# A change to a kernel

A Trainium2 kernel in Tile for eight cores. Each change is traced through the code before it is run; then its result is given, and at the end why.

## The inputs

From the reference program:

~~~python
kernel_name = 'mk_flamingo_gated_d1_seqx_r2_4315b5'
~~~

The reference program's inputs, by name, type and shape, before any split over the cores:

~~~text
x: bfloat16 [2, 2048, 512]
ctx_1024: bfloat16 [2, 154, 512]
g_xattn: bfloat16 [1]
g_ffn: bfloat16 [1]
L0_xattn_W_kv: bfloat16 [512, 1024]
L0_xattn_b_kv: bfloat16 [1024]
L0_xattn_W_o: bfloat16 [512, 512]
L0_xattn_b_o: bfloat16 [512]
L0_ffn_router_w: bfloat16 [512, 8]
L0_ffn_router_b: bfloat16 [8]
L0_ffn_w1: bfloat16 [8, 512, 2048]
L0_ffn_b1: bfloat16 [8, 2048]
L0_ffn_w2: bfloat16 [8, 2048, 512]
L0_ffn_b2: bfloat16 [8, 512]
~~~

## The kernel

This version passes the check below.

~~~python
import ml_dtypes
import numpy as np
import concourse.bass as bass
from concourse import mybir
from concourse.ap import dram_disjoint_views
BF = mybir.dt.bfloat16
F16 = mybir.dt.float16
F32 = mybir.dt.float32
I32 = mybir.dt.int32
A = mybir.AluOpType
AF = mybir.ActivationFunctionType
AX = mybir.AxisListType
RG = [list(range(8))]
ALL8 = ("core_a", "core_b", "hbm")
NT = 4
H = 16
KV = 154
KP = 160
NG = 6
K = 1024
THR = [0.0, 2.0**-12, 2.0**-9, 2.0**-7, 0.03125, 0.0625, 0.09375, 0.109375, 0.125,
       0.15625, 0.1875, 0.21875, 0.25, 0.3125, 0.375, 0.5]
TOP = 1.0625
def input_shard_spec():
    return {
        "x": ("core_a", ("core_b", "hbm"), None),
        "ctx_1024": ("core_a", None, None),
        "L0_ffn_w1": (ALL8, None, None),
        "L0_ffn_b1": (ALL8, None),
        "L0_ffn_w2": (ALL8, None, None),
        "L0_ffn_b2": (ALL8, None),
    }
def _consts():
    p = np.arange(128)
    b, s, h, f = {}, {}, {}, {}
    b["ident"] = np.eye(128)
    b["ltri"] = (p[:, None] < p[None, :]).astype(np.float64) - 1.0
    b["ones"] = np.ones((128, 128))
    r = np.arange(32)[:, None]
    s["ktb"] = np.repeat(r == np.arange(16)[None, :], KP, axis=1)
    s["ktc"] = np.repeat(r == np.arange(18)[None, :], 32, axis=1) * (r < 16)
    h["rep32"] = (p[:, None] == (p[None, :] % 32))
    h["e16"] = (p[:, None] // 8 == np.arange(16)[None, :])
    h["iotav"] = np.tile(np.repeat(np.arange(32.0), 32), (128, 1))
    h["val"] = np.arange(32)[None, :] * 128.0 + p[:, None] - 2048.0
    f["ident"] = np.eye(128)
    f["q4"] = (p[:, None] // 32 == np.arange(4)[None, :])
    thr = np.array(THR)
    f["thr0"] = thr[p // 8][:, None]
    f["kp"] = (p // 8)[:, None]
    f["dlo"] = np.tile(np.diff(thr, prepend=0.0), (128, 1))
    wid = np.append(np.diff(thr), TOP - thr[-1]) / 16.0
    f["dw"] = np.tile(np.diff(wid, prepend=0.0), (128, 1))
    packs = []
    for parts, dt in ((b, ml_dtypes.bfloat16), (s, ml_dtypes.bfloat16), (h, np.float16), (f, np.float32)):
        off, o = {}, 0
        for k, v in parts.items():
            off[k] = (o, v.shape[1])
            o += v.shape[1]
        packs.append((np.concatenate([np.asarray(v, np.float64) for v in parts.values()], axis=1).astype(dt), off))
    return packs
def kernel(tc, ins, outs):
    nc = tc.nc
    x, ctx, out = ins["x"], ins["ctx_1024"], outs[0]
    wkv, bkv = ins["L0_xattn_W_kv"], ins["L0_xattn_b_kv"]
    wo, bo = ins["L0_xattn_W_o"], ins["L0_xattn_b_o"]
    rw, rb = ins["L0_ffn_router_w"], ins["L0_ffn_router_b"]
    w1, b1 = ins["L0_ffn_w1"], ins["L0_ffn_b1"]
    w2, b2 = ins["L0_ffn_w2"], ins["L0_ffn_b2"]
    (cbd, cbo), (csd, cso), (chd, cho), (cfd, cfo) = _consts()
    cbdr = nc.inline_tensor(cbd, name="kcb")
    csdr = nc.inline_tensor(csd, name="kcs")
    chdr = nc.inline_tensor(chd, name="kch")
    cfdr = nc.inline_tensor(cfd, name="kcf")
    with tc.manual_schedule(), tc.sbuf_pool(name="sb", bufs=1) as sb, tc.sbuf_pool(name="wk", bufs=2) as wk, \
            tc.psum_pool(name="pp", bufs=1) as pp, \
            tc.tile_pool(name="dr", bufs=1, space=bass.MemoryType.DRAM) as dp:
        def ps(shape, tag, dt=F32, bufs=2):
            return pp.tile(shape, dt, name=tag, bufs=bufs)
        cx = sb.tile([128, 2, 512], BF, name="cx")
        xs = sb.tile([128, NT, 512], BF, name="xs", tag="xs")
        wkvs = sb.tile([128, 4, 1024], BF, name="wkvs", tag="wkvs")
        idb = sb.tile([128, 128], BF, name="idb")
        ktb = sb.tile([128, 16, KP], BF, name="ktb")
        ktc = sb.tile([128, NG, 96], BF, name="ktc")
        bkz = sb.tile([128, 1024], BF, name="bkz")
        boz = sb.tile([128, 512], BF, name="boz")
        b2z = sb.tile([128, 512], BF, name="b2z")
        rbz = sb.tile([128, 8], BF, name="rbz")
        gx = sb.tile([128, 2], BF, name="gx")
        zt = sb.tile([128, 1024], BF, name="zt")
        one = sb.tile([128, 160], BF, name="one")
        nc.vector.memset(bkz[:], 0)
        nc.vector.memset(zt[:], 0)
        nc.vector.memset(one[:], 1.0)
        warm = sb.tile([1, 1], F32, name="warm")
        nc.vector.memset(warm[:], 0)
        nc.vector.memset(ktb[0:96, :, :], 0)
        nc.vector.memset(ktc[0:96, :, :], 0)
        nc.gpsimd.memset(rbz[:], 0)
        nc.gpsimd.memset(boz[:], 0)
        xv = x.rearrange("b (t p) d -> p (b t) d", p=128)
        nc.sync.dma_start(out=cx[:, 0, :], in_=ctx[0, 0:128, :])
        nc.sync.dma_start(out=xs[:], in_=xv)
        for c in range(4):
            nc.sync.dma_start(out=wkvs[:, c, :], in_=wkv[128 * c:128 * c + 128, :])
        nc.scalar.dma_start(out=cx[0:26, 1, :], in_=ctx[0, 128:154, :])
        nc.scalar.dma_start(out=idb[:], in_=cbdr[:, 0:128])
        nc.scalar.dma_start(out=bkz[0:1, :], in_=bkv.rearrange("(o f) -> o f", o=1))
        nc.scalar.dma_start(out=ktb[96:128, :, :], in_=csdr[:, 0:16 * KP].rearrange("p (h k) -> p h k", k=KP))
        nc.scalar.dma_start(out=ktc[96:128, :, :], in_=csdr[:, 16 * KP:].rearrange("p (g k) -> p g k", k=96))
        nc.scalar.activation(warm[:], warm[:], AF.Exp)
        nc.gpsimd.dma_start(out=gx[:, 0:1], in_=ins["g_xattn"].rearrange("(o f) -> o f", o=1).to_broadcast([128, 1]))
        nc.gpsimd.dma_start(out=gx[:, 1:2], in_=ins["g_ffn"].rearrange("(o f) -> o f", o=1).to_broadcast([128, 1]))
        nc.gpsimd.dma_start(out=boz[0:1, :], in_=bo.rearrange("(o f) -> o f", o=1))
        nc.gpsimd.dma_start(out=rbz[0:1, :], in_=rb.rearrange("(o f) -> o f", o=1))
        wos = sb.tile([128, 4, 512], BF, name="wos")
        nc.sync.dma_start(out=wos[:], in_=wo.rearrange("(c p) n -> p c n", p=128))
        rws = sb.tile([128, 4, 8], BF, name="rws")
        with nc.allow_non_contiguous_dma(reason="small"):
            nc.sync.dma_start(out=rws[:], in_=rw.rearrange("(c p) n -> p c n", p=128))
        cf = sb.tile([128, cfd.shape[1]], F32, name="cf")
        nc.sync.dma_start(out=cf[:], in_=cfdr[:, :])
        cb = sb.tile([128, 256], BF, name="cb")
        nc.sync.dma_start(out=cb[:], in_=cbdr[:, 128:384])
        ch = sb.tile([128, chd.shape[1]], F16, name="ch")
        nc.sync.dma_start(out=ch[:], in_=chdr[:, :])
        b1r = sb.tile([16, 128], BF, name="b1r")
        nc.sync.dma_start(out=b1r[:], in_=b1[0].rearrange("(c p) -> c p", p=128))
        nc.gpsimd.memset(b2z[:], 0)
        nc.sync.dma_start(out=b2z[0:1, :], in_=b2[:, :])
        w1s = sb.tile([128, 4, 2048], BF, name="w1s", tag="w1s")
        nc.sync.dma_start(out=w1s[:], in_=w1[0].rearrange("(c p) n -> p c n", p=128))
        w2s = sb.tile([128, 16, 512], BF, name="w2s")
        nc.sync.dma_start(out=w2s[:], in_=w2[0].rearrange("(c p) n -> p c n", p=128))
        ybuf = [dp.tile([4096, 256], BF, name=f"ybuf{h}") for h in range(2)]
        xall = dp.tile([4096, 512], BF, name="xall")
        for h in range(2):
            for q in range(4):
                nc.sync.dma_start(out=ybuf[h][1024 * q:1024 * q + 1024, :].rearrange("(a p e) d -> p a (e d)", p=128, a=2),
                                  in_=zt[:].unsqueeze(1).to_broadcast([128, 2, 1024]))
        ltri, ones = cb[:, 0:128], cb[:, 128:256]
        def cH(k, rows=128):
            o, n = cho[k]
            return ch[0:rows, o:o + n]
        def c32(k, rows=128):
            o, n = cfo[k]
            return cf[0:rows, o:o + n]
        half = sb.tile([128, 1], F32, name="half")
        mrow = [sb.tile([128, 128], BF, name=f"mrow{i}") for i in range(2)]
        va0 = sb.tile([128, 16, 33], BF, name="va0")
        va1 = sb.tile([96, NG, 3, 33], BF, name="va1")
        xT = sb.tile([128, NT, NG, 128], BF, name="xT")
        nc.gpsimd.memset(half[:], -0.5)
        for m in mrow:
            nc.gpsimd.memset(m[:], 0)
        nc.gpsimd.memset(va0[:, :, 32:33], 1.0)
        nc.gpsimd.memset(va1[:], 0)
        for j in range(3):
            nc.gpsimd.memset(va1[32 * j:32 * j + 26, :, j, 32:33], 1.0)
        def ln_stats(src, name):
            st = wk.tile([128, 6], F32, name=name + "st")
            nc.vector.bn_stats(out=st[:], in_=src)
            mv = wk.tile([128, 2], F32, name=name + "mv")
            nc.vector.bn_aggr(out=mv[:], in_=st[:])
            rs = wk.tile([128, 1], F32, name=name + "rs")
            ve = wk.tile([128, 1], F32, name=name + "ve")
            nc.vector.tensor_scalar(out=ve[:], in0=mv[:, 1:2], scalar1=1e-5, scalar2=None, op0=A.add)
            nc.gpsimd.tensor_tensor(out=rs[:], in0=ve[:], in1=half[:], op=A.pow)
            return mv, rs
        def ln_apply(dst, src, mv, rs):
            nc.vector.tensor_scalar(out=dst, in0=src, scalar1=mv[:, 0:1], scalar2=rs[:, 0:1],
                                    op0=A.subtract, op1=A.mult)
        live = {}
        xn1 = sb.tile([128, NT, 96 * NG], BF, name="xn1")
        nc.gpsimd.memset(xn1[:, :, 512:], 0)
        def ln1(i):
            ln_apply(xn1[:, i, 0:512], xs[:, i, :], *live["l1", i])
        def ln1_stats(i):
            live["l1", i] = ln_stats(xs[:, i, :], f"l1{i}")
        def ln1_rows(i):
            t = ps([96, NG, 128], "tp", BF)
            for g in range(NG):
                nc.tensor.transpose(t[:, g, :], xn1[:, i, 96 * g:96 * g + 96], idb[:])
            nc.scalar.copy(xT[0:96, i, :, :], t[:])
        def spin(n):
            wp = ps([128, 512], "wo", bufs=1)
            for k in range(n):
                nc.tensor.matmul(wp[:], zt[:, 0:128], zt[:, 0:512], start=True, stop=True)
        spin(6)
        tg = sb.tile([128, 2], F32, name="tg")
        nc.scalar.activation(tg[:], gx[:], AF.Tanh)
        wk4 = wkvs[:].rearrange("p c (h t d) -> p c h t d", h=16, t=2)
        bk4 = bkz[:].rearrange("p (h t d) -> p h t d", h=16, t=2)
        wks = sb.tile([128, 4, 16, 32], BF, name="wks", tag="wks")
        bks = sb.tile([128, 16, 32], BF, name="bks")
        cxT = sb.tile([128, 4, KP], BF, name="cxT")
        cxr = sb.tile([128, 4, 3, 32], BF, name="cxr")
        tcx = ps([128, 4, KP], "st", BF)
        for c in range(4):
            nc.tensor.transpose(tcx[:, c, 0:128], cx[:, 0, 128 * c:128 * c + 128], idb[:])
            nc.tensor.transpose(tcx[:, c, 128:154], cx[0:26, 1, 128 * c:128 * c + 128], idb[0:26, 0:26])
        nc.scalar.copy(cxT[:, :, 0:KV], tcx[:, :, 0:KV])
        nc.scalar.copy(cxT[:, :, KV:KP], tcx[:, :, 0:KP - KV])
        ln1_stats(0)
        nc.vector.tensor_copy(cxr[:], cxT[:, :, 128:160].unsqueeze(2).to_broadcast([128, 4, 3, 32]))
        nc.vector.tensor_copy(bks[:], bk4[:, :, 0, :])
        ln1_stats(1)
        bop = ps([128, 512], "st")
        nc.tensor.matmul(bop[:], one[:, 0:128], boz[:], start=True, stop=True)
        bog = sb.tile([128, 512], F32, name="bog")
        nc.scalar.mul(bog[:], bop[:], tg[:, 0:1])
        spin(6)
        ln1(0)
        ln1_rows(0)
        nc.vector.tensor_copy(wks[:, 0], wk4[:, 0, :, 0, :])
        nc.vector.tensor_copy(wks[:, 1], wk4[:, 1, :, 0, :])
        ln1(1)
        ln1_rows(1)
        nc.vector.tensor_copy(wks[:, 2], wk4[:, 2, :, 0, :])
        nc.vector.tensor_copy(wks[:, 3], wk4[:, 3, :, 0, :])
        x1 = sb.tile([128, NT, 512], F32, name="x1")
        def pre_residual(i):
            nc.gpsimd.tensor_tensor(out=x1[:, i, :], in0=xs[:, i, :], in1=bog[:], op=A.add)
        spin(2)
        wkf, bkf = wks[:].rearrange("p c h d -> p c (h d)"), bks[:].rearrange("p h d -> p (h d)")
        isq = float(1.0 / np.sqrt(32.0))
        for q in range(2):
            kp = ps([96, 3, KP], "mx")
            for gg in range(3):
                g = 3 * q + gg
                w = 96 if g < 5 else 32
                for c in range(4):
                    nc.tensor.matmul(kp[0:w, gg, :], wkf[:, c, 96 * g:96 * g + w], cxT[:, c, :], start=c == 0, stop=False)
                nc.tensor.matmul(kp[0:w, gg, :], bkf[:, 96 * g:96 * g + w], one[:], start=False, stop=True)
            for j in range(3):
                r = slice(32 * j, 32 * j + 32)
                n = 3 if q == 0 or j == 0 else 2
                h0 = 9 * q + j
                dst = ktb[r, h0:min(16, h0 + 3 * n):3, :]
                if q == 1:
                    nc.vector.tensor_scalar(out=dst, in0=kp[r, 0:n, :], scalar1=isq, scalar2=None, op0=A.mult)
                else:
                    nc.scalar.mul(dst, kp[r, 0:n, :], isq)
        vp = ps([128, 512], "st")
        for c in range(4):
            nc.tensor.matmul(vp[:], cxT[:, c, 0:128], wk4[:, c, :, 1, :], start=c == 0, stop=False)
        nc.tensor.matmul(vp[:], one[:, 0:128], bk4[:, :, 1, :], start=False, stop=True)
        vr = ps([96, 512], "st")
        for c in range(4):
            nc.tensor.matmul(vr[:], cxr[:, c].rearrange("p r k -> p (r k)"), wk4[:, c, :, 1, :], start=c == 0, stop=False)
        nc.tensor.matmul(vr[:], one[:, 0:96], bk4[:, :, 1, :], start=False, stop=True)
        nc.scalar.copy(va0[:, :, 0:32], vp[:].rearrange("p (h d) -> p h d", d=32))
        vr3 = vr[:].rearrange("p (h d) -> p h d", d=32)
        for j in range(3):
            r = slice(32 * j, 32 * j + 26)
            n = 6 if j == 0 else 5
            nc.scalar.copy(va1[r, 0:n, j, 0:32], vr3[r, j:min(16, j + 3 * n):3, :])
        for j in range(3):
            r = slice(32 * j, 32 * j + 32)
            n = 6 if j == 0 else 5
            nc.gpsimd.tensor_copy(ktc[r, 0:n, 32 * j:32 * j + 32], ktb[r, j:min(16, j + 3 * n):3, 128:160])
        xn2 = sb.tile([128, NT, 512], BF, name="xn2")
        scx = sb.tile([128, NT, 16, 8], F32, name="scx")
        def max_mm(i, g):
            n = 3 if g < 5 else 1
            mx = ps([128, 512], "mx")
            nc.tensor.matmul(mx[:, 0:n * KV].rearrange("p (h k) -> p h k", k=KV), xT[0:96, i, g, :],
                             ktb[0:96, 3 * g:3 * g + n, 0:KV], start=True, stop=True)
            live["mx", i, g] = mx
        def max_red(i, g):
            n = 3 if g < 5 else 1
            nc.vector.tensor_reduce(mrow[i % 2][:, 96 + 3 * g:96 + 3 * g + n],
                                    live["mx", i, g][:, 0:n * KV].rearrange("p (h k) -> p h k", k=KV),
                                    axis=AX.X, op=A.max, negate=True)
        def max_rows(i):
            mt = ps([128, 128], "tp", BF)
            nc.tensor.transpose(mt[:], mrow[i % 2][:], idb[:])
            nc.scalar.copy(xT[96:128, i, :, :], mt[96:128, :].unsqueeze(1).to_broadcast([32, NG, 128]))
        def exp_mm(i, k):
            if k < 2:
                g0, n = ((0, 4), (4, 2))[k]
                st = ps([96, 4, 128], "st")
                for g in range(g0, g0 + n):
                    nc.tensor.matmul(st[:, g - g0, :], ktc[:, g, :], xT[:, i, g, :], start=True, stop=True)
            else:
                st = ps([128, 4, 128], "st")
                for j in range(4):
                    h = 4 * (k - 2) + j
                    nc.tensor.matmul(st[:, j, :], ktb[:, h, 0:128], xT[:, i, h // 3, :], start=True, stop=True)
            live["st", i, k] = st
        def exp_act(i, k):
            if k == 0:
                live["a0", i] = wk.tile([128, 16, 128], BF, name="a0")
                live["a1", i] = wk.tile([96, NG, 128], BF, name="a1")
            st = live["st", i, k]
            if k < 2:
                g0, n = ((0, 4), (4, 2))[k]
                nc.scalar.activation(live["a1", i][:, g0:g0 + n, :], st[:, 0:n, :], AF.Exp)
            else:
                nc.scalar.activation(live["a0", i][:, 4 * (k - 2):4 * (k - 2) + 4, :], st[:], AF.Exp)
        def values(i, b):
            a0, a1 = live["a0", i], live["a1", i]
            av = ps([128, 8, 33], "av", bufs=1)
            first = True
            for g in range(NG):
                lo, hi = max(3 * g, 8 * b), min(3 * g + 3, 8 * b + 8, 16)
                if lo < hi:
                    nc.tensor.matmul(av[:, lo - 8 * b:hi - 8 * b, :], a1[:, g, :], va1[:, g, lo - 3 * g:hi - 3 * g, :],
                                     start=first, stop=False, skip_group_check=True)
                    first = False
            for hh in range(8):
                h = 8 * b + hh
                nc.tensor.matmul(av[:, hh, :], a0[:, h, :], va0[:, h, :], start=False, stop=True, skip_group_check=True)
            live["av", i] = av
        def denominators(i, b):
            rd = wk.tile([128, 8], F32, name="rd")
            nc.vector.reciprocal(rd[:], live["av", i][:, :, 32])
            live["rd", i] = rd
        def normalise(i, b):
            if b == 0:
                live["an", i] = wk.tile([128, 512], BF, name="an")
            nc.vector.scalar_tensor_tensor(
                out=live["an", i][:, 256 * b:256 * b + 256].rearrange("p (h d) -> p h d", d=32),
                in0=live["av", i][:, :, 0:32], scalar=tg[:, 0:1],
                in1=live["rd", i][:].unsqueeze(2).to_broadcast([128, 8, 32]), op0=A.mult, op1=A.mult)
        def an_rows(i):
            t = ps([128, 4, 128], "tp", BF)
            for c in range(4):
                nc.tensor.transpose(t[:, c, :], live["an", i][:, 128 * c:128 * c + 128], idb[:])
            live["anT", i] = wk.tile([128, 4, 128], BF, name="anT")
            nc.scalar.copy(live["anT", i][:], t[:])
        def project(i):
            xp = ps([128, 512], "wo", bufs=1)
            for c in range(4):
                nc.tensor.matmul(xp[:], live["anT", i][:, c, :], wos[:, c, :], start=c == 0, stop=c == 3)
            live["xp", i] = xp
        def residual(i):
            sm = wk.tile([128, 1], F32, name="sm")
            nc.vector.scalar_tensor_tensor(out=x1[:, i, :], in0=live["xp", i][:], scalar=1.0, in1=x1[:, i, :],
                                           op0=A.mult, op1=A.add, accum_out=sm[:])
            live["sm", i] = sm
        def mean2(i):
            nmean = wk.tile([128, 1], F32, name="nmean")
            nc.vector.tensor_scalar(out=nmean[:], in0=live["sm", i][:], scalar1=-1.0 / 512, scalar2=None, op0=A.mult)
            live["nm", i] = nmean
        def var2(i):
            sq = wk.tile([128, 512], BF, name="sq", bufs=1)
            ss = wk.tile([128, 1], F32, name="ss")
            nc.scalar.activation(sq[:], x1[:, i, :], AF.Square, bias=live["nm", i][:, 0:1], accum_out=ss[:])
            live["ss", i] = ss
        def rstd2(i):
            ve = wk.tile([128, 1], F32, name="ve2")
            nc.vector.tensor_scalar(out=ve[:], in0=live["ss", i][:], scalar1=1.0 / 512, scalar2=1e-5, op0=A.mult, op1=A.add)
            rs = wk.tile([128, 1], F32, name="rs2")
            nc.gpsimd.tensor_tensor(out=rs[:], in0=ve[:], in1=half[:], op=A.pow)
            live["rs", i] = rs
        def send_tokens(i):
            cc.remote_dma_broadcast_einops(xall[:, :].rearrange("(r i p) f -> r i p f", r=8, i=NT)[:, i], xn2[:, i, :],
                                           remote_sem=cc.sems[i], repeat="R p f -> S R p f")
        def norm2(i):
            nc.vector.tensor_scalar(out=xn2[:, i, :], in0=x1[:, i, :], scalar1=live["nm", i][:, 0:1],
                                    scalar2=live["rs", i][:, 0:1], op0=A.add, op1=A.mult)
            if i < NT - 1:
                send_tokens(i)
        def norm2_rows(i):
            t = ps([128, 4, 128], "tp", BF)
            for c in range(4):
                nc.tensor.transpose(t[:, c, :], xn2[:, i, 128 * c:128 * c + 128], idb[:])
            live["x2T", i] = wk.tile([128, 4, 128], BF, name="x2T")
            nc.scalar.copy(live["x2T", i][:], t[:])
        def route(i):
            lg = ps([128, 8], "tp")
            for c in range(4):
                nc.tensor.matmul(lg[:], live["x2T", i][:, c, :], rws[:, c, :], start=c == 0, stop=False)
            nc.tensor.matmul(lg[:], one[:, 0:128], rbz[:], start=False, stop=True)
            live["lg", i] = lg
        def route_exp(i):
            nm = wk.tile([128, 1], F32, name="nm")
            nc.vector.tensor_reduce(nm[:], live["lg", i][:], axis=AX.X, op=A.max, negate=True)
            live["ex", i], live["se", i] = wk.tile([128, 8], F32, name="ex"), wk.tile([128, 1], F32, name="se")
            nc.scalar.activation(live["ex", i][:], live["lg", i][:], AF.Exp, bias=nm[:, 0:1], accum_out=live["se", i][:])
        def route_recip(i):
            se = live["se", i]
            nc.vector.reciprocal(se[:], se[:])
        def route_scores(i):
            nc.vector.tensor_scalar(out=scx[:, i], in0=live["ex", i][:].unsqueeze(1).to_broadcast([128, 16, 8]),
                                    scalar1=live["se", i][:, 0:1], scalar2=None, op0=A.mult)
        PLAN = {}
        def at(slot, rank, fn, *arg):
            PLAN.setdefault(slot, []).append((rank, fn, arg))
        for k in range(6):
            at(k, 1, max_mm, k)
            at(k + 1, 3, max_red, k)
            at(k + 8, 2, exp_mm, k)
            at(k + 9, 3, exp_act, k)
        at(7, 4, max_rows)
        for b in range(2):
            at(13 + 2 * b, 4, values, b)
            at(14 + 2 * b, 0, denominators, b)
            at(14 + 2 * b, 4, normalise, b)
        at(17, 4, an_rows)
        at(18, 4, project)
        at(19, 4, residual)
        at(20, 0, mean2)
        at(20, 4, var2)
        at(21, 4, rstd2)
        at(22, 4, norm2)
        at(23, 4, norm2_rows)
        at(24, 4, route)
        at(25, 4, route_exp)
        at(26, 0, route_recip)
        at(26, 4, route_scores)
        LATE = {0: [(ln1_stats, 2), (pre_residual, 0)], 1: [(ln1, 2), (ln1_rows, 2)], 3: [(ln1_stats, 3), (pre_residual, 1)],
                4: [(ln1, 3), (ln1_rows, 3)], 7: [(pre_residual, 2)], 12: [(pre_residual, 3)]}
        vb = sb.tile([128, 512], F32, name="vb")
        scT = sb.tile([128, 512], F32, name="scT")
        with tc.collective(replica_groups=RG, shared_outs=[vb[:], xall[:, :]], sems=5) as cc:
            for slot in range(6 * NT + 21):
                todo = [(rank, i, fn, arg) for i in range(NT) for rank, fn, arg in PLAN.get(slot - 6 * i, [])]
                todo += [(3.5, i, fn, ()) for fn, i in LATE.get(slot, [])]
                for rank, i, fn, arg in sorted(todo, key=lambda e: (e[0], e[1])):
                    fn(i, *arg)
            scp = ps([128, 512], "st")
            for i in range(NT):
                nc.tensor.transpose(scp[:, 128 * i:128 * i + 128], scx[:, i].rearrange("p t e -> p (t e)"), c32("ident"))
            nc.vector.tensor_copy(scT[:], scp[:])
            nv = cc.remote_dma_broadcast_einops(vb[:], scT[:], remote_sem=cc.sems[4],
                                                rearrange="R (t S) f -> S (t R) f", sizes={"t": 16, "S": 8})
            send_tokens(NT - 1)
            cc.wait_inc(cc.sems[4], nv, acquire=[vb[:]])
            for i in range(NT):
                cc.wait_inc(cc.sems[i], 16, acquire=[xall[:, :].rearrange("(r i p) f -> r i p f", r=8, i=NT)[:, i]])
        bp = ps([128, 16], "tp", BF)
        nc.tensor.transpose(bp[:], b1r[:], idb[0:16, 0:16])
        b1f = sb.tile([128, 16], F32, name="b1f")
        nc.scalar.copy(b1f[:], bp[:])
        b2p = ps([128, 512], "wo", bufs=1)
        nc.tensor.matmul(b2p[:], one[:, 0:128], b2z[:], start=True, stop=True)
        b2b = sb.tile([128, 512], BF, name="b2b")
        nc.scalar.copy(b2b[:], b2p[:])
        vtp = ps([128, 4, 8], "tp")
        for i in range(NT):
            nc.tensor.transpose(vtp[:, i, :], vb[0:8, 128 * i:128 * i + 128], c32("ident", 8)[:, 0:8])
        vT = sb.tile([128, 8, 4], F32, name="vT")
        nc.scalar.copy(vT[:], vtp[:].rearrange("p i r -> p r i"))
        junk = sb.tile([128, 512], BF, name="junk")
        thr = c32("thr0")
        lo = u = None
        NPASS = 4
        for it in range(NPASS):
            cnt = sb.tile([128, 1], F16, name=f"cnt{it}")
            nc.vector.tensor_scalar(out=junk[:], in0=vb[:], scalar1=thr, scalar2=None, op0=A.is_ge,
                                    op1=A.add, accum_out=cnt[:])
            cp = ps([128, 16], "tp")
            nc.tensor.matmul(cp[:], cnt[:].to_broadcast([128, 128]), cH("e16"), start=True, stop=True)
            ind = sb.tile([128, 16], F32, name=f"ind{it}")
            nlo = sb.tile([128, 1], F32, name=f"lo{it}")
            if it == 0:
                nu = sb.tile([128, 1], F32, name=f"u{it}")
                nc.vector.scalar_tensor_tensor(out=ind[:], in0=cp[:], scalar=float(K), in1=c32("dlo"),
                                               op0=A.is_ge, op1=A.mult, accum_out=nlo[:])
                nc.vector.scalar_tensor_tensor(out=ind[:], in0=cp[:], scalar=float(K), in1=c32("dw"),
                                               op0=A.is_ge, op1=A.mult, accum_out=nu[:])
            else:
                nm1 = sb.tile([128, 1], F32, name=f"nm{it}")
                nc.vector.tensor_scalar(out=ind[:], in0=cp[:], scalar1=float(K), scalar2=-1.0, op0=A.is_ge,
                                        op1=A.add, accum_out=nm1[:])
                nc.vector.scalar_tensor_tensor(out=nlo[:], in0=nm1[:], scalar=u[:, 0:1], in1=lo[:],
                                               op0=A.mult, op1=A.add)
                nu = sb.tile([128, 1], F32, name=f"u{it}")
                if it < NPASS - 1:
                    nc.vector.tensor_scalar(out=nu[:], in0=u[:], scalar1=1.0 / 16, scalar2=None, op0=A.mult)
                else:
                    nu = u
            lo, u = nlo, nu
            if it < NPASS - 1:
                nthr = sb.tile([128, 1], F32, name=f"thr{it}")
                nc.vector.scalar_tensor_tensor(out=nthr[:], in0=c32("kp"), scalar=u[:, 0:1], in1=lo[:],
                                               op0=A.mult, op1=A.add)
                thr = nthr[:, 0:1]
        hi = sb.tile([128, 1], F32, name="hi")
        nc.vector.tensor_tensor(out=hi[:], in0=lo[:], in1=u[:], op=A.add)
        vTf = vT[:].rearrange("p r i -> p (r i)")
        msk = sb.tile([128, 64], BF, name="msk")
        nc.vector.tensor_scalar(out=msk[:, 0:32], in0=vTf, scalar1=hi[:, 0:1], scalar2=None, op0=A.is_ge)
        nc.vector.scalar_tensor_tensor(out=msk[:, 32:64], in0=vTf, scalar=lo[:, 0:1], in1=msk[:, 0:32],
                                       op0=A.is_ge, op1=A.subtract)
        cum = ps([128, 64], "tp")
        nc.tensor.matmul(cum[:], ltri, msk[:], start=True, stop=True)
        tot = ps([128, 64], "tp")
        nc.tensor.matmul(tot[:], ones, msk[:], start=True, stop=True)
        inc = sb.tile([128, 64], F32, name="inc")
        nc.vector.tensor_tensor_scan(out=inc[:], data0=ones[:, 0:64], data1=tot[:], initial=1.0,
                                     op0=A.mult, op1=A.add)
        pos = sb.tile([128, 64], F32, name="pos")
        nc.vector.tensor_tensor(out=pos[:], in0=cum[:], in1=inc[:], op=A.add)
        nc.vector.tensor_tensor(out=pos[:], in0=pos[:], in1=msk[:], op=A.mult)
        slot = sb.tile([128, 32], F32, name="slot")
        nc.vector.tensor_tensor(out=slot[:], in0=pos[:, 0:32], in1=pos[:, 32:64], op=A.add)
        shi = sb.tile([128, 32], F32, name="shi")
        nc.vector.tensor_scalar(out=shi[:], in0=slot[:], scalar1=-16.5, scalar2=1.0 / 32, op0=A.add, op1=A.mult)
        nc.vector.tensor_scalar(out=shi[:], in0=shi[:], scalar1=12582912.0, scalar2=12582912.0,
                                op0=A.add, op1=A.subtract)
        slo = sb.tile([128, 32], F32, name="slo")
        nc.vector.scalar_tensor_tensor(out=slo[:], in0=shi[:], scalar=-32.0, in1=slot[:], op0=A.mult, op1=A.add)
        sl16 = sb.tile([128, 32], F16, name="sl16")
        nc.vector.tensor_scalar(out=sl16[:], in0=slo[:], scalar1=-1.0, scalar2=None, op0=A.add)
        sh16 = sb.tile([128, 32], F16, name="sh16")
        nc.vector.tensor_copy(sh16[:], shi[:])
        ohl = sb.tile([128, 32, 32], F16, name="ohl")
        ohh = sb.tile([128, 32, 32], F16, name="ohh")
        ohv = sb.tile([128, 32, 32], F16, name="ohv")
        iov = cH("iotav").rearrange("p (v c) -> p v c", c=32)
        nc.vector.tensor_tensor(out=ohh[:], in0=iov, in1=sh16[:].unsqueeze(1).to_broadcast([128, 32, 32]), op=A.is_equal)
        nc.vector.tensor_tensor(out=ohv[:], in0=ohh[:], in1=cH("val").unsqueeze(1).to_broadcast([128, 32, 32]), op=A.mult)
        nc.vector.tensor_tensor(out=ohl[:], in0=iov, in1=sl16[:].unsqueeze(1).to_broadcast([128, 32, 32]), op=A.is_equal)
        zp = ps([32, 32], "tp")
        for c in range(32):
            nc.tensor.matmul(zp[:], ohl[:, :, c], ohv[:, :, c], start=c == 0, stop=c == 31)
        zs = sb.tile([32, 32], F16, name="zs")
        nc.vector.tensor_copy(zs[:], zp[:])
        ep = ps([128, 8, 4], "tp")
        nc.tensor.matmul(ep[:].rearrange("p g q -> p (g q)"), cH("rep32", 32), zs[:], start=True, stop=True)
        em = sb.tile([128, 8, 4], F32, name="em")
        nc.vector.tensor_tensor(out=em[:], in0=ep[:], in1=c32("q4").unsqueeze(1).to_broadcast([128, 8, 4]), op=A.mult)
        es = sb.tile([128, 8], F32, name="es")
        nc.vector.tensor_reduce(es[:], em[:], axis=AX.X, op=A.add)
        idx = sb.tile([128, 8], I32, name="idx")
        nc.vector.tensor_scalar(out=idx[:], in0=es[:], scalar1=2048.0, scalar2=None, op0=A.add)
        xe = sb.tile([128, 4, K], BF, name="xe", tag="wkvs")
        xg = [sb.tile([128, 4, 512], BF, name=f"xg{q}", tag=("xs", "wks")[q]) for q in range(2)]
        for g in range(8):
            nc.gpsimd.indirect_dma_start(out=xg[g // 4][:, g % 4, :], out_offset=None, in_=xall[:, :],
                                         in_offset=bass.IndirectOffsetOnAxis(ap=idx[:, g:g + 1], axis=0))
        scg = sb.tile([128, NT, 8], F32, name="scg")
        nc.gpsimd.tensor_scalar(out=scg[:], in0=scx[:, :, 0, :], scalar1=tg[:, 1:2], scalar2=None, op0=A.mult)
        dg = sb.tile([128, NT, 8, 128], BF, name="dg")
        for i in range(NT):
            for e in range(8):
                nc.gpsimd.tensor_scalar(out=dg[:, i, e, :], in0=idb[:], scalar1=scg[:, i, e:e + 1],
                                        scalar2=None, op0=A.mult)
        def token_rows(g):
            t = ps([128, 4, 128], "tp", BF)
            for c in range(4):
                nc.tensor.transpose(t[:, c, :], xg[g // 4][:, g % 4, 128 * c:128 * c + 128], idb[:])
            nc.vector.tensor_copy(xe[:, :, 128 * g:128 * g + 128], t[:])
        hT = sb.tile([128, 16, K], BF, name="hT")
        rot = [0]
        def bank():
            rot[0] += 1
            return ps([128, 256], ("mx", "st")[rot[0] % 2])
        token_rows(0)
        token_rows(1)
        for s in range(4):
            for f in range(16):
                if s < 3 and f in (7, 15):
                    token_rows(2 * s + 2 + f // 8)
                hp = bank()
                for c in range(4):
                    nc.tensor.matmul(hp[:], w1s[:, c, 128 * f:128 * f + 128], xe[:, c, 256 * s:256 * s + 256],
                                     start=c == 0, stop=c == 3)
                dst = hT[:, f, 256 * s:256 * s + 256]
                if f % 2 == 0:
                    nc.scalar.activation(dst, hp[:], AF.Relu, bias=b1f[:, f:f + 1])
                else:
                    nc.vector.tensor_scalar(out=dst, in0=hp[:], scalar1=b1f[:, f:f + 1], scalar2=0.0,
                                            op0=A.add, op1=A.max)
        for h in range(2):
            scat = []
            for g in range(8):
                op = bank()
                for f in range(16):
                    nc.tensor.matmul(op[:], hT[:, f, 128 * g:128 * g + 128], w2s[:, f, 256 * h:256 * h + 256],
                                     start=f == 0, stop=f == 15)
                eo = wk.tile([128, 256], BF, name="eo", bufs=8)
                nc.vector.tensor_tensor(out=eo[:], in0=op[:], in1=b2b[:, 256 * h:256 * h + 256], op=A.add)
                si = nc.gpsimd.indirect_dma_start(out=ybuf[h][:, :], out_offset=bass.IndirectOffsetOnAxis(ap=idx[:, g:g + 1], axis=0),
                                             in_=eo[:], in_offset=None)
                tc.declare_no_dep(si.ins, group=f"sc{h}", reason="scatter rows are unique")
                tc.add_to_no_dep_group(f"sc{h}", si.ins)
                scat.append(si.ins.name)
            yin = sb.tile([128, 8, 4, 256], BF, name="yin")
            with tc.collective(replica_groups=RG, shared_outs=[yin[:]], sems=1) as cc:
                n = cc.remote_dma_broadcast_einops(yin[:], ybuf[h][:, :], remote_sem=cc.sems[0],
                                                   rearrange="R (S i p) f -> S p R i f", sizes={"i": 4, "p": 128, "S": 8})
                for nm_ in scat:
                    tc.add_manual_dep(cc.last_trigger.ins, nm_,
                                      mybir.DependencyInfo(mybir.DependencyClass.Sync, mybir.DependencyReason.DATA),
                                      reason="all scatters before the exchange")
                cc.wait_inc(cc.sems[0], n, acquire=[yin[:]])
            fin = sb.tile([128, NT, 256], BF, name=f"fin{h}")
            for i in range(NT):
                cpz = ps([128, 256], "tp")
                for e in range(8):
                    nc.tensor.matmul(cpz[:], dg[:, i, e, :], yin[:, e, i, :], start=e == 0, stop=e == 7)
                nc.vector.tensor_tensor(out=fin[:, i, :], in0=cpz[:], in1=x1[:, i, 256 * h:256 * h + 256], op=A.add)
            full = sb.tile([128, 8, NT, 256], BF, name="full", tag="w1s")
            with tc.collective(replica_groups=RG, shared_outs=[full[:]], sems=1) as cc:
                n = cc.remote_dma_broadcast_einops(full[:], fin[:], remote_sem=cc.sems[0],
                                                   repeat="R p i f -> S p R i f")
                cc.wait_inc(cc.sems[0], n, acquire=[full[:]])
            ov = out.rearrange("b s d -> (b s) d").rearrange("(r p) d -> p r d", p=128)
            nc.sync.dma_start(out=ov[:, :, 256 * h:256 * h + 256], in_=full[:].rearrange("p r i f -> p (r i) f"))
~~~

## The check

Each version is built for the chip and then run in the instruction-level simulator with its race detector on. The run must end, and the outputs must be finite and agree with the reference within bounds. A version can fail by a data race, a semaphore race, a deadlock, NaN or inf, wrong values, a read of memory that it has not written, or a refusal by the build. The simulator fills memory that was never written with NaN and refuses most reads of bytes that still belong to an earlier tile. Tile gives a tile its slot at its first write; tiles of one tag take their slots in the order in which the code first writes them, while other ready work may be reordered; a deadlock over slots is found when the kernel is built. The race detector takes semaphore waits and drains, with what follows from them, as order. Queue order serves between TensorE's matmuls and transposes, except in the row-tile case below; on another engine it does not order a compute instruction's write after an earlier compute instruction's read, whatever the distance. It also counts as data races, when nothing orders them, two engines on one PSUM bank and 32-partition quadrant, reads included; two matmuls from different row tiles of one tiling mode into one bank and quadrant; and two Pool instructions in which different Q7 cores both read or both write the same 16 partitions, the cores being counted from each operand's start partition. A wait on an engine's compute instruction covers its earlier compute instructions. Most reads of SBUF or PSUM bytes last written under another tensor's name are refused, padding included.

## Change 1, to the kernel above

~~~diff
--- before.py
+++ after.py
@@ -2,7 +2,7 @@
 import numpy as np
 import concourse.bass as bass
 from concourse import mybir
-from concourse.ap import dram_disjoint_views
+from concourse.libnrt import PhysicalAddress, get_dma_mask_from_physical, logical_to_physical_core_id
 BF = mybir.dt.bfloat16
 F16 = mybir.dt.float16
 F32 = mybir.dt.float32
@@ -21,6 +21,13 @@
 THR = [0.0, 2.0**-12, 2.0**-9, 2.0**-7, 0.03125, 0.0625, 0.09375, 0.109375, 0.125,
        0.15625, 0.1875, 0.21875, 0.25, 0.3125, 0.375, 0.5]
 TOP = 1.0625
+def _rank0_route(arm):
+    base = arm.logical - arm.logical % 8
+    home = logical_to_physical_core_id(base, arm.node_id_4)
+    pa = PhysicalAddress.from_phys(home, node_id=arm.node_id_4)
+    def mask(rank):
+        return get_dma_mask_from_physical(logical_to_physical_core_id(base + rank, arm.node_id_4), home)
+    return arm.logical % 8, pa, mask
 def input_shard_spec():
     return {
         "x": ("core_a", ("core_b", "hbm"), None),
@@ -83,7 +90,7 @@
         idb = sb.tile([128, 128], BF, name="idb")
         ktb = sb.tile([128, 16, KP], BF, name="ktb")
         ktc = sb.tile([128, NG, 96], BF, name="ktc")
-        bkz = sb.tile([128, 1024], BF, name="bkz")
+        bkz = sb.tile([128, 1024], BF, name="bkz", tag="bkz")
         boz = sb.tile([128, 512], BF, name="boz")
         b2z = sb.tile([128, 512], BF, name="b2z")
         rbz = sb.tile([128, 8], BF, name="rbz")
@@ -133,12 +140,11 @@
         nc.sync.dma_start(out=w1s[:], in_=w1[0].rearrange("(c p) n -> p c n", p=128))
         w2s = sb.tile([128, 16, 512], BF, name="w2s")
         nc.sync.dma_start(out=w2s[:], in_=w2[0].rearrange("(c p) n -> p c n", p=128))
-        ybuf = [dp.tile([4096, 256], BF, name=f"ybuf{h}") for h in range(2)]
+        ybuf = [dp.tile([4096, 128], BF, name=f"ybuf{h}") for h in range(4)]
         xall = dp.tile([4096, 512], BF, name="xall")
-        for h in range(2):
-            for q in range(4):
-                nc.sync.dma_start(out=ybuf[h][1024 * q:1024 * q + 1024, :].rearrange("(a p e) d -> p a (e d)", p=128, a=2),
-                                  in_=zt[:].unsqueeze(1).to_broadcast([128, 2, 1024]))
+        for h in range(4):
+            nc.sync.dma_start(out=ybuf[h][:, :].rearrange("(a p e) d -> p a (e d)", p=128, a=4),
+                              in_=zt[:].unsqueeze(1).to_broadcast([128, 4, 1024]))
         ltri, ones = cb[:, 0:128], cb[:, 128:256]
         def cH(k, rows=128):
             o, n = cho[k]
@@ -208,7 +214,7 @@
         ln1_stats(1)
         bop = ps([128, 512], "st")
         nc.tensor.matmul(bop[:], one[:, 0:128], boz[:], start=True, stop=True)
-        bog = sb.tile([128, 512], F32, name="bog")
+        bog = sb.tile([128, 512], F32, name="bog", tag="bog")
         nc.scalar.mul(bog[:], bop[:], tg[:, 0:1])
         spin(6)
         ln1(0)
@@ -545,7 +551,7 @@
             for c in range(4):
                 nc.tensor.transpose(t[:, c, :], xg[g // 4][:, g % 4, 128 * c:128 * c + 128], idb[:])
             nc.vector.tensor_copy(xe[:, :, 128 * g:128 * g + 128], t[:])
-        hT = sb.tile([128, 16, K], BF, name="hT")
+        hT = sb.tile([128, 16, K], BF, name="hT", tag="hT")
         rot = [0]
         def bank():
             rot[0] += 1
@@ -566,39 +572,69 @@
                 else:
                     nc.vector.tensor_scalar(out=dst, in0=hp[:], scalar1=b1f[:, f:f + 1], scalar2=0.0,
                                             op0=A.add, op1=A.max)
-        for h in range(2):
-            scat = []
-            for g in range(8):
-                op = bank()
-                for f in range(16):
-                    nc.tensor.matmul(op[:], hT[:, f, 128 * g:128 * g + 128], w2s[:, f, 256 * h:256 * h + 256],
-                                     start=f == 0, stop=f == 15)
-                eo = wk.tile([128, 256], BF, name="eo", bufs=8)
-                nc.vector.tensor_tensor(out=eo[:], in0=op[:], in1=b2b[:, 256 * h:256 * h + 256], op=A.add)
-                si = nc.gpsimd.indirect_dma_start(out=ybuf[h][:, :], out_offset=bass.IndirectOffsetOnAxis(ap=idx[:, g:g + 1], axis=0),
-                                             in_=eo[:], in_offset=None)
-                tc.declare_no_dep(si.ins, group=f"sc{h}", reason="scatter rows are unique")
-                tc.add_to_no_dep_group(f"sc{h}", si.ins)
-                scat.append(si.ins.name)
-            yin = sb.tile([128, 8, 4, 256], BF, name="yin")
-            with tc.collective(replica_groups=RG, shared_outs=[yin[:]], sems=1) as cc:
-                n = cc.remote_dma_broadcast_einops(yin[:], ybuf[h][:, :], remote_sem=cc.sems[0],
-                                                   rearrange="R (S i p) f -> S p R i f", sizes={"i": 4, "p": 128, "S": 8})
-                for nm_ in scat:
-                    tc.add_manual_dep(cc.last_trigger.ins, nm_,
-                                      mybir.DependencyInfo(mybir.DependencyClass.Sync, mybir.DependencyReason.DATA),
-                                      reason="all scatters before the exchange")
-                cc.wait_inc(cc.sems[0], n, acquire=[yin[:]])
-            fin = sb.tile([128, NT, 256], BF, name=f"fin{h}")
+        finp = [sb.tile([128, NT, 128], BF, name=f"fin{h}") for h in range(2)] + [sb.tile([128, NT, 256], BF, name="fin2", tag="bog")]
+        yin = [sb.tile([128, 2, 8, NT, 128], BF, name="yin0"), sb.tile([128, 2, 8, NT, 128], BF, name="yin1", tag="w1s")]
+        full = [sb.tile([128, 8, NT, 128], BF, name="full0", tag="wkvs"), sb.tile([128, 8, NT, 128], BF, name="full1", tag="full1")]
+        acc = sb.tile([128, NT, 128], F32, name="acc", tag="bkz")
+        ov = out.rearrange("b s d -> (b s) d").rearrange("(r p) d -> p r d", p=128)
+        scat = [[] for _ in range(4)]
+        def l2(h, g):
+            op = ps([128, 128], ("mx", "st")[g % 2])
+            for f in range(16):
+                nc.tensor.matmul(op[:], hT[:, f, 128 * g:128 * g + 128], w2s[:, f, 128 * h:128 * h + 128],
+                                 start=f == 0, stop=f == 15)
+            eo = wk.tile([128, 128], BF, name="eo", bufs=8)
+            nc.vector.tensor_tensor(out=eo[:], in0=op[:], in1=b2b[:, 128 * h:128 * h + 128], op=A.add)
+            si = nc.gpsimd.indirect_dma_start(out=ybuf[h][:, :], out_offset=bass.IndirectOffsetOnAxis(ap=idx[:, g:g + 1], axis=0),
+                                              in_=eo[:], in_offset=None)
+            tc.declare_no_dep(si.ins, group=f"sc{h}", reason="scatter rows are unique")
+            tc.add_to_no_dep_group(f"sc{h}", si.ins)
+            scat[h].append(si.ins.name)
+        def exchange(cc, h, sem):
+            y = yin[h // 2][:, h % 2]
+            n = cc.remote_dma_broadcast_einops(y, ybuf[h][:, :], remote_sem=sem,
+                                               rearrange="R (S i p) f -> S p R i f", sizes={"i": NT, "p": 128, "S": 8})
+            for nm_ in scat[h]:
+                tc.add_manual_dep(cc.last_trigger.ins, nm_,
+                                  mybir.DependencyInfo(mybir.DependencyClass.Sync, mybir.DependencyReason.DATA),
+                                  reason="all scatters before the exchange")
+            cc.wait_inc(sem, n, acquire=[y])
+        def combine_dve(h, e):
             for i in range(NT):
-                cpz = ps([128, 256], "tp")
+                nc.vector.scalar_tensor_tensor(
+                    out=finp[h][:, i, :] if e == 7 else acc[:, i, :], in0=yin[h // 2][:, h % 2, e, i, :],
+                    scalar=scg[:, i, e:e + 1], in1=x1[:, i, 128 * h:128 * h + 128] if e == 0 else acc[:, i, :],
+                    op0=A.mult, op1=A.add)
+        def combine_pe(h, dst):
+            for i in range(NT):
+                cpz = ps([128, 128], "tp")
                 for e in range(8):
-                    nc.tensor.matmul(cpz[:], dg[:, i, e, :], yin[:, e, i, :], start=e == 0, stop=e == 7)
-                nc.vector.tensor_tensor(out=fin[:, i, :], in0=cpz[:], in1=x1[:, i, 256 * h:256 * h + 256], op=A.add)
-            full = sb.tile([128, 8, NT, 256], BF, name="full", tag="w1s")
-            with tc.collective(replica_groups=RG, shared_outs=[full[:]], sems=1) as cc:
-                n = cc.remote_dma_broadcast_einops(full[:], fin[:], remote_sem=cc.sems[0],
-                                                   repeat="R p i f -> S p R i f")
-                cc.wait_inc(cc.sems[0], n, acquire=[full[:]])
-            ov = out.rearrange("b s d -> (b s) d").rearrange("(r p) d -> p r d", p=128)
-            nc.sync.dma_start(out=ov[:, :, 256 * h:256 * h + 256], in_=full[:].rearrange("p r i f -> p (r i) f"))
+                    nc.tensor.matmul(cpz[:], dg[:, i, e, :], yin[h // 2][:, h % 2, e, i, :], start=e == 0, stop=e == 7)
+                nc.vector.tensor_tensor(out=dst[:, i, :], in0=cpz[:], in1=x1[:, i, 128 * h:128 * h + 128], op=A.add)
+        def send_home(cc, dst, src, sem):
+            for arm in tc.SwitchCoreId([mybir.EngineType.Pool], n=512):
+                rank, pa, mask = _rank0_route(arm)
+                cc.remote_dma(dst[:, rank], src[:], remote_sem=sem, pid=pa.pnc, routing_id=pa.rid,
+                              dma_engine_mask=mask(rank))
+                if rank == 0:
+                    cc.wait_inc(sem, sum(mask(r).bit_count() for r in range(8)), acquire=[dst[:]])
+        with tc.collective(replica_groups=RG, shared_outs=[yin[0][:], yin[1][:], full[0][:], full[1][:]], sems=5) as cc:
+            for h in range(4):
+                for g in range(8):
+                    l2(h, g)
+                    if h > 0 and g == 2:
+                        exchange(cc, h - 1, cc.sems[h - 1])
+                    if h >= 2:
+                        combine_dve(h - 2, g)
+                    if h == 3 and g == 1:
+                        send_home(cc, full[0], finp[0], cc.sems[3])
+                        nc.sync.dma_start(out=ov[:, :, 0:128], in_=full[0][:].rearrange("p r i f -> p (r i) f"))
+            combine_pe(2, finp[2][:, :, 0:128])
+            send_home(cc, full[1], finp[1], cc.sems[4])
+        fl = sb.tile([128, 8, NT, 256], BF, name="fl", tag="hT")
+        with tc.collective(replica_groups=RG, shared_outs=[yin[1][:], fl[:]], sems=2) as cc:
+            exchange(cc, 3, cc.sems[0])
+            nc.sync.dma_start(out=ov[:, :, 128:256], in_=full[1][:].rearrange("p r i f -> p (r i) f"))
+            combine_pe(3, finp[2][:, :, 128:256])
+            send_home(cc, fl, finp[2], cc.sems[1])
+        nc.sync.dma_start(out=ov[:, :, 256:512], in_=fl[:].rearrange("p r i f -> p (r i) f"))
~~~

### Trace

1. Hunks in order.
- Import swapped: `dram_disjoint_views` goes; the physical-address helpers arrive, with `_rank0_route`.
- `bkz`, `bog` and `hT` get explicit tags.
- `ybuf` becomes four [4096,128] DRAM tiles, each zeroed by one DMA.
- New tiles: `finp`, `yin` (two), `full` (two), `acc`, `fl`, with tags `bog`, `w1s`, `wkvs`, `full1`, `bkz`, `hT`.
- Layer 2 runs in four column quarters on PSUM tags `mx`/`st`, with four exchanges on `cc.sems[0..2]` and then `cc.sems[0]` of a second collective.
- Quarters 0 and 1 combine on VectorE, quarters 2 and 3 on TensorE.
- `send_home` replaces the broadcast of the result. Three output DMAs replace two.

2. Removed import: does any line still call `dram_disjoint_views`? The printed kernel has no other use. Closed.

3. Zero fill: does `"(a p e) d -> p a (e d)"` with a=4 cover 4096 rows? 4·128·e = 4096 gives e=8, and e·d = 8·128 = 1024, the width of `zt`. The source broadcasts to [128,4,1024]. All 4096 rows are covered.

4. Space. New or changed bytes per partition: yin0 is 2·8·4·128·2 = 16384, as the old `yin`. yin1 is 16384 in `w1s` (4·2048·2 = 16384). full0 is 8192 in `wkvs` (8192). full1 adds 8192. fin0 and fin1 take 2048 against 4096 before. `eo` takes 8·256 = 2048 against 4096. fin2 is 2048 in `bog` (2048), `acc` 2048 in `bkz` (2048), and `fl` 16384 in `hT` (32768). The net growth is 4096.

5. The total is near the limit, so it is summed. From cx through the prologue constants and weights (cx, xs, wkvs, idb, ktb, ktc, bkz, boz, b2z, rbz, gx, zt, one, wos, rws, cf, cb, ch, b1r, w1s, w2s): about 67960. mrow, va0, va1, xT, xn1: 13508. wks, bks, cxT, cxr, bog: 9216. x1, xn2, scx, vb, scT: 18432. b2b, junk, the three one-hots, dg: 16384. hT: 32768. yin0, full1, fin0, fin1: 26624. Sum 184892. Small `sb` tiles with 32-byte padding come to about 2692. The `wk` pool holds a0 8192, a1 3072, an 2048, anT 2048, sq 1024, x2T 2048, eo 2048 = 20480, plus about 1600 of small tiles. Total about 209664. The Trainium skill's SBUF page gives about 208 KiB usable. It fits by roughly 3200 bytes.

6. Tag reuse: can a new tile arrive while the old one is in use? `w1s` and `xe` are last read by the layer-1 matmuls, written in code before the first collective opens. `bkz` is last read by the `vr` matmul, `bog` by `pre_residual(3)`. `hT` is last read by `l2(3, 7)`, before the `fl` collective. No slot waits on something later in code order. No cycle shows.

7. `l2` for h=0, g=0: the output [128,128] fp32 is 512 bytes in one bank, 16 matmuls with `start=f == 0`. `b2b[:, 0:128]` is added by VectorE with one PSUM input, legal. The last trip h=3, g=7 reads `w2s[:, f, 384:512]`, within 512. `eo` rotates over 8 buffers; the ninth write must await the scatter of the first, a tracked read.

8. `exchange` at h=1, g=2 sends quarter 0, after all eight `scat[0]` names exist, and the trigger depends on each. `yin[0][:, 0]` is the target. h=2 sends quarter 1, h=3 sends quarter 2 to `yin[1][:, 0]`, and the second collective sends quarter 3 to `yin[1][:, 1]`. Each semaphore receives one exchange. Each core sends before its own wait, so cores do not block one another here.

9. `combine_dve(0, g)` runs at h=2, after the wait for quarter 0 at h=1. e=0 takes `x1`, e=1..6 update `acc` elementwise in place, e=7 writes `finp[0]`. `scg` is fp32 [128,1] per use, written before. All SBUF operands start at partition 0, so the two-quadrant rule of VectorE is not touched. `combine_dve(1, 0)` overwrites `acc` at h=3, ordered by tracked dependencies. The value is x1 + Σ gate·y, as the old matmul form. It holds.

10. `send_home(cc, full[0], finp[0], cc.sems[3])` at h=3, g=1. Every rank r issues a remote DMA of its `finp[0]` into `dst[:, rank]`, with `pid=pa.pnc, routing_id=pa.rid`. `_rank0_route` computes `home` from `base`, where base is the group's first logical core. So for r = 0, 3, 7 alike the target is rank 0's `full[0]`, at slices 0, 3, 7. Rank 0's wait of Σ `mask(r).bit_count()` counts all eight arrivals. On rank 0 the buffer is completely written and acquired.

11. What is in `full[0]` on ranks 1 to 7? No rank sends to any home but rank 0, and the wait stands under `if rank == 0:`. Nothing local writes `full[0]`. Yet the next line is outside the arm and unguarded: `nc.sync.dma_start(out=ov[:, :, 0:128], in_=full[0][:].rearrange("p r i f -> p (r i) f"))`. All eight cores execute it.

12. The bytes on rank 1: `full[0]` has tag `wkvs` with one buffer, first `wkvs`, then `xe`. `token_rows` wrote `xe[:, :, 128 * g:...]` over all 8192 bytes of the slot. Rank 1's DMA therefore reads 8192 bytes per partition last written under the name `xe`. Could naming it in `shared_outs` supply data? It declares that peers may write; the printed lines show no peer doing so. The check refuses most reads of bytes last written under another tensor's name.

13. The other two output DMAs repeat it: `full[1]` has the fresh tag `full1`, so ranks 1 to 7 read memory that was never written there; `fl` lies in the slot of `hT`. The old broadcast with `repeat="R p i f -> S p R i f"` had filled all eight. Whether only rank 0's output is compared is not printed, but the read itself occurs on every core.

14. Remaining places. `combine_pe(2)` reads `yin[1][:, 0]`, acquired at h=3, g=2. The second collective shares `yin[1][:]`, of which half 0 has then been read. `combine_pe(3, ...)` follows its exchange. `finp[2]` is filled in halves before the last send. The internals of `tc.SwitchCoreId` and `cc.remote_dma` are not printed; no fault is claimed from them.

15. Weighing: the unguarded read of `full[0]` on ranks 1 to 7 is certain on every schedule and is met before the reads of `full[1]` and `fl`. Space is tight but fits, and no race or cycle was found. The forecast is a refused read of another tile's data; the remaining doubt is whether the seven other cores' reads are held to the rule.

Verdict before the run: it reads memory that it has not written, or goes out of bounds (chance of passing: 27 in 100).

### Result

The version read memory that it had not written, or went out of bounds.

~~~text
concourse.bass_interp.WorkerFailure: Worker process crashed during simulation: 2 (exit code 1), 3 (exit code 1), 5 (exit code 1), 6 (exit code 1), 7 (exit code 1)
Worker 2 raised RuntimeError: Attempt to read data for sbuf tensor full0_1554 (id: 178) accessed memory that's potentially conflicting with
- xe_1054 (line 537, id: 167)
(The other workers' errors are in this exception's `raised`, and on stderr.)
~~~

## Trying a fix

Steps 11 and 12 found it. In the message `full0_1554` is `full[0]` and `xe_1054` the earlier tenant of tag `wkvs`; worker 2 is a rank that nobody sends to. The repair places all three output reads in the arm of rank 0, after `cc.wait_inc`.

~~~diff
--- before.py
+++ after.py
@@ -612,5 +612,5 @@
                     nc.tensor.matmul(cpz[:], dg[:, i, e, :], yin[h // 2][:, h % 2, e, i, :], start=e == 0, stop=e == 7)
                 nc.vector.tensor_tensor(out=dst[:, i, :], in0=cpz[:], in1=x1[:, i, 128 * h:128 * h + 128], op=A.add)
-        def send_home(cc, dst, src, sem):
+        def send_home(cc, dst, src, sem, c0, c1):
             for arm in tc.SwitchCoreId([mybir.EngineType.Pool], n=512):
                 rank, pa, mask = _rank0_route(arm)
@@ -619,4 +619,5 @@
                 if rank == 0:
                     cc.wait_inc(sem, sum(mask(r).bit_count() for r in range(8)), acquire=[dst[:]])
+                    nc.gpsimd.dma_start(out=ov[:, :, c0:c1], in_=dst[:].rearrange("p r i f -> p (r i) f"))
         with tc.collective(replica_groups=RG, shared_outs=[yin[0][:], yin[1][:], full[0][:], full[1][:]], sems=5) as cc:
             for h in range(4):
@@ -628,13 +629,10 @@
                         combine_dve(h - 2, g)
                     if h == 3 and g == 1:
-                        send_home(cc, full[0], finp[0], cc.sems[3])
-                        nc.sync.dma_start(out=ov[:, :, 0:128], in_=full[0][:].rearrange("p r i f -> p (r i) f"))
+                        send_home(cc, full[0], finp[0], cc.sems[3], 0, 128)
             combine_pe(2, finp[2][:, :, 0:128])
-            send_home(cc, full[1], finp[1], cc.sems[4])
+            send_home(cc, full[1], finp[1], cc.sems[4], 128, 256)
         fl = sb.tile([128, 8, NT, 256], BF, name="fl", tag="hT")
         with tc.collective(replica_groups=RG, shared_outs=[yin[1][:], fl[:]], sems=2) as cc:
             exchange(cc, 3, cc.sems[0])
-            nc.sync.dma_start(out=ov[:, :, 128:256], in_=full[1][:].rearrange("p r i f -> p (r i) f"))
             combine_pe(3, finp[2][:, :, 128:256])
-            send_home(cc, fl, finp[2], cc.sems[1])
-        nc.sync.dma_start(out=ov[:, :, 256:512], in_=fl[:].rearrange("p r i f -> p (r i) f"))
+            send_home(cc, fl, finp[2], cc.sems[1], 256, 512)
~~~

Only rank 0 now reads `full[0]`, `full[1]` and `fl`, each after its arm's full count. The reads use the Pool queue, the engine the switch names. Pool on rank 0 then waits inside the arm, but the peers' sends need only exchanges that rank 0 triggered earlier, so no cycle appears. Space is unchanged. The risks are a check that compares the outputs of ranks 1 to 7, and a semaphore race that the first fault hid. Chance of passing: 66 in 100.

The patched version passed the check.

The run confirms the guard on the three stores, though no hunk ran alone and the patched version was not run on a chip. The patch cures the fault. It also adds an order: rank 0's Pool queue waits in the arm before its later Pool work, the exchange of quarter 2 and quarter 3's later scatters included. The pass also settles the try's first risk: the check accepts stores from rank 0 alone. "a rank that nobody sends to" is too wide: `exchange` pushes `yin` slices to all ranks; only `send_home` leaves it out.

## Why change 1 failed

The rule is the check's: most reads of bytes last written under another tensor's name are refused, this DMA's among them. Before the change, every core received all eight slices and acquired `full[:]`, so the unguarded store was sound on each of them.

On a chip (not run) ranks 1 to 7 would send leftover `xe` values from `full[0]` to their `out`. Whether that harms the result depends on whether `out` is one buffer for all cores and whose copy counts, which the printed code does not say.

The trace in hindsight. The forecast was right. Steps 10 to 12 decided it: one receiver, an unguarded store, `xe` in the slot.

Step 8's conclusion that the cores do not block one another holds, but its reason is loose: `cc.wait_inc` executes nothing by default, so no core waits inside `exchange` for the arrivals from its peers, while that core's later accesses of `y` wait for the count.

Step 5's total of about 209664 rests on estimated small tiles; the run reached simulation, so space is settled.

Step 13's further stores carry the same fault, and the patched version moves both into rank 0's arm. The result settles step 15's doubt: the other cores' reads are held to the rule. Step 14 left `tc.SwitchCoreId` and `cc.remote_dma` unprinted; the patched version keeps them.

To carry over. When an all-core broadcast becomes a gather to one core, check that every core that later reads the destination has received and acquired it, or has itself written the bytes that it reads.
